# A change to a kernel

A Trainium2 kernel in raw Bass. Each change is traced through the code before it is run; then its result is given, and at the end why.

## The inputs

From the reference program:

~~~python
kernel_name = 'mk_vit_tower_d1_tok_img768_r4_baa32f'
~~~

The reference program's inputs, by name, type and shape:

~~~text
x: float32 [128, 3, 64, 64]
L0_tok_W: float32 [192, 768]
L0_tok_b: float32 [192]
L0_attn_W_attn: float32 [192, 576]
L0_attn_b_attn: float32 [576]
L0_attn_W_proj: float32 [192, 192]
L0_attn_b_proj: float32 [192]
L0_ffn_norm_scale: float32 [192]
L0_ffn_gate_w: float32 [16, 192]
L0_ffn_gate_b: float32 [16]
L0_ffn_mlp1_w: float32 [16, 768, 192]
L0_ffn_mlp1_b: float32 [16, 768]
L0_ffn_mlp2_w: float32 [16, 192, 384]
L0_ffn_mlp2_b: float32 [16, 192]
~~~

## The kernel

This version passes the check below. Parts that the changes do not touch are left out, as marked.

~~~python
import math
from contextlib import ExitStack
import numpy as np
import concourse.bass as bass
from concourse import mybir
ALU = mybir.AluOpType
ACT = mybir.ActivationFunctionType
AX_X = mybir.AxisListType.X
F32 = mybir.dt.float32
BF16 = mybir.dt.bfloat16
I32 = mybir.dt.int32
U32 = mybir.dt.uint32
P = 128
TOKENS = 2048
TILES = TOKENS // P
# ... lines 16 to 97 left out
def build(nc, x, consts, w_tok, b_tok, w_qkv, b_qkv, w_proj, nscale, w_gate, b_gate,
          w1, b1, w2, b2, out):
    routed = nc.dram_tensor("routed_rows", (SPARE + P, ROW), F32, kind="Internal").ap()
    with ExitStack() as ctx:
# ... lines 102 to 228 left out
        names = ("embedded h0_ready stats1_ready mv1_ready ve1_ready rstd1_ready xn_ready xn_turned xnT_ready "
                 "qk_done v_done rope_c_ready rope_s_ready qk_ready v_ready q_turned k_turned qT_ready k_spread_ready scores_done "
                 "half_s_ready sc1_ready rmax_ready sc2_ready prob_ready rsum_ready rinv_done rinv_ready p_pair_ready pT_ready "
                 "p_spread_ready pv_done yT_ready proj_done h1_ready stats2_ready mv2_ready "
# ... lines 233 to 288 left out
        def slots_of(pair, n):
            if pair is None:
# ... lines 291 to 373 left out
        def _(pe):
            mm, turn = nc.tensor.matmul, nc.tensor.transpose
            def bank_free(*owed):
                for name, count in owed:
                    wait(pe, s[name], count)
# ... lines 379 to 416 left out
            def project(t):
                pe.wait_ge(s["yT_ready"], t + 1)
                for c in range(YCH):
                    last = mm(ps_p, yT[:, c, :], wproj_sb[:, c, :], start=(c == 0), stop=(c == YCH - 1))
                last.then_inc(s["proj_done"], 1)
# ... lines 422 to 473 left out
                first_whole(j, buf, True, (0,))
            def first_end(j, buf):
                pe.wait_ge(r["rT_ready"], 4)
                first_whole(j, buf, True, (1,))
                first_rest(j, buf, False).then_inc(r["first_done"], 1)
            def second_layer(j, buf, expert):
                pe.wait_ge(r["act_ready"], j + 1)
                wait(pe, r["y_out_ready"], j - 1)
                for c in range(ICH):
                    last = mm(ps_yo[buf % 2], act_sb[buf % 4][:, c, :],
                              w2_sb[:, bass.ds(expert, 1), c, :].rearrange("p a f -> p (a f)"),
                              start=(c == 0), stop=(c == ICH - 1))
                last.then_inc(r["experts_done"], 1)
            def expert_of(j):
                return pe.value_load(table_i[0:1, 0, bass.ds(j, 1)], min_val=0, max_val=EXPERTS - 1)
            def turn_early(pair):
                for j in (2 * pair, 2 * pair + 1):
                    pe.wait_ge(rows_in[j], 16)
                    for c in range(2):
                        a = c * (DIM - P)
                        last = turn(ps_rT_early[j % 4][:, c, :], rows[j][:, a:a + P], ident)
                    last.then_inc(r["rows_turned"], 1)
            def second_early(j):
                second_layer(j, j, expert_of(j))
            pe.wait_ge(wtok_in, 16)
            def drain_ranks(t):
                bank_free(("place_ready", t), ("rope_s_ready", TILES))
                rank(t)
            def drain_weights(t):
                bank_free(("combT_ready", t), ("tT_ready", t + 2) if t < TILES - 3 else ("sc1_ready", TILES))
                turn_weights(t)
            def drain_project(t):
                bank_free(("h1_ready", t), ("v_ready", TILES))
                project(t)
            def drain_turn(t):
                bank_free(("tT_ready", t), ("xnT_ready", TILES), ("combT_ready", min(t - 1, TILES - 3)))
                turn_halves(t, ps_tT, packet[t % PACKETS], "t_row_ready", "t_turned")
            def drain_gate(t):
                bank_free(("top_i_ready", t), ("qT_ready", TILES))
                gate(t)
            def drain_bias(t):
                bank_free(("base_full", t), ("h0_ready", TILES))
                if t >= TILES - 3:
                    bank_free(("tT_ready", t + 2))
                experts_bias(t)
            def drain_values(t):
                bank_free(("yT_ready", t), ("place_ready", TILES - 5))
                values(t, t % 2)
            def drain(n):
                last = TILES - 1
                if n == TILES + 1:
                    bank_free(("qT_ready", last), ("top_i_ready", last - 3))
                    turn_halves(last, ps_qT, qk[:, 0:DIM], "qk_ready", "q_turned")
                    bank_free(("k_spread_ready", last))
                    turn_halves(last, ps_kT, qk[:, DIM:2 * DIM], "qk_ready", "k_turned")
# ... lines 529 to 566 stand in the diff
                    return drain(n)
                par = n % 2
                if 1 < n < FILLING:
                    bank_free(("h0_ready", n))
                    embed(n, par, 16 * (n // 2 + 1))
                if tile(1) is not None:
                    bank_free(("xnT_ready", seen(1, 1)), ("tT_ready", seen(5, 1)))
                    turn_halves(tile(1), ps_xT, xn, "xn_ready", "xn_turned")
                if tile(2) is not None:
                    bank_free(("qT_ready", seen(2, 1)), ("top_i_ready", seen(5, 1)))
                    turn_halves(tile(2), ps_qT, qk[:, 0:DIM], "qk_ready", "q_turned")
                    bank_free(("k_spread_ready", seen(2, 1)))
                    turn_halves(tile(2), ps_kT, qk[:, DIM:2 * DIM], "qk_ready", "k_turned")
                if tile(5) is not None:
                    bank_free(("tT_ready", seen(5, 1)), ("xnT_ready", seen(1)))
# ... lines 582 to 590 stand in the diff
                if tile(6) is not None:
                    bank_free(("place_ready", seen(6, 1)), ("yT_ready", seen(3, 1)))
                    if tile(6) >= TILES - 2:
                        bank_free(("h1_ready", TILES))
                    rank(tile(6))
                    if tile(6) == TILES - 1:
                        mm(ps_cnt_late, ones_bf[:], chosen[:], start=True, stop=False)
                        mm(ps_cnt_late, ones_bf[:], chosen_before[:], start=False, stop=True).then_inc(counted, 1)
                    bank_free(("combT_ready", seen(6, 1)), ("sc1_ready", seen(2, 1)))
                    turn_weights(tile(6))
                if tile(4) is not None:
                    bank_free(("h1_ready", seen(4, 1)), ("v_ready", seen(1, 1)))
                    project(tile(4))
                if tile(0) is not None and n >= FILLING:
                    t = tile(0)
                    bank_free(("h0_ready", seen(0, 1)), ("base_full", seen(6, 1)))
                    embed(t, par, 16 * (t // 2 + 1))
                if n == 0:
                    embed(0, 0, 16)
                    bank_free(("h0_ready", 1))
                    embed(1, 1, 16)
                    pe.wait_ge(consts_in, 16)
                    pe.wait_ge(wqkv_in, 32)
                    pe.wait_ge(setup_pool, 3)
                    pe.wait_ge(setup_act, 2)
                if n == 2:
                    pe.wait_ge(wsmall_in, 16 * 6)
                    pe.wait_ge(setup_dve, 3)
# ... lines 619 to 624 stand in the diff
                if tile(6) is not None:
                    bank_free(("base_full", seen(6, 1)), ("h0_ready", seen(0)))
                    if tile(6) >= TILES - 3:
                        bank_free(("tT_ready", seen(5)))
                    if tile(6) == TILES - 1:
                        first_end(0, 0)
                        bank_free(("top_i_ready", TILES))
                        first_layer(1, 1, False)
                    experts_bias(tile(6))
                if tile(1) is not None:
                    bank_free(("v_ready", seen(1, 1)), ("h1_ready", seen(4)))
                    v_product(tile(1))
                if tile(3) is not None:
                    bank_free(("yT_ready", seen(3, 1)), ("place_ready", seen(6)))
                    values(tile(3), (n - 3) % 2)
                if n == TILES + 4:
                    bank_free(("place_ready", TILES - 2), ("base_full", TILES - 3))
                    first_begin(0, 0)
            unrolled(STAGES, TILES, step)
            first_layer(2, 2, True)
            first_layer(3, 3, False)
            pe.wait_ge(s["combT_ready"], TILES)
            pe.wait_ge(table_step, TABLE_STEPS)
            for i, a in enumerate((0, 1, 2, 10)):
                mm(ps_tab[:, i * FINAL:(i + 1) * FINAL], of_tile[0:FINAL, a:a + 1], ident[0:FINAL, 0:FINAL],
                   start=True, stop=True)
            mm(ps_valid, of_tile[0:FINAL, 3:4].to_broadcast([FINAL, P]), ident[0:FINAL, 0:FINAL],
               start=True, stop=True).then_inc(table_turned, 1)
            pe.wait_ge(s["base_full"], TILES)
            second_early(0)
            pe.wait_ge(r["rT_ready"], 2)
            turn_early(2)
            first_layer(4, 4, True)
            pe.wait_ge(table_ready, 1)
            pe.wait_ge(pad_to_ready, 1)
            second_early(1)
            first_layer(5, 5, False)
            for j in range(2, EARLY):
                second_early(j)
            pe.wait_ge(s["row_i_ready"], TILES)
            for j in (EARLY, EARLY + 1):
                turn_rows(j, j, 16)
            def r_step(pair, seen, n):
                for i, (j, buf) in enumerate(slots_of(pair(1), n - 1)):
                    first_layer(j, buf, i == 0)
                if isinstance(pair(2), int) and pair(2) < EARLY_PAIRS:
                    experts = []
                else:
                    experts = [expert_of(j) for j, buf in slots_of(pair(2), n - 2)]
                for j, buf in slots_of(pair(0), n):
                    turn_rows(j, buf, 16 * (j // NX + 1) if isinstance(j, int) else (j - buf) * (16 // NX) + 16)
                for (j, buf), expert in zip(slots_of(pair(2), n - 2), experts):
                    second_layer(j, buf, expert)
            pipeline(pe, R_STAGES, R_PAIRS, r_step, NX // 2, SLOTS // 2, EARLY_PAIRS + 1)
        @block.scalar
        def _(act):
            def copy(dst, src):
                return nc.scalar.activation(dst, src, ACT.Copy)
            for tile_T in (xnT, tT):
                act.wait_ge(setup_pool, 1)
                copy(tile_T[HALF:HALF + 1, 1, :], ones_bf[HALF:HALF + 1, :]).then_inc(setup_act, 1)
            def move(t, dst, src, done, free, ready):
                act.wait_ge(s[done], t + 1)
                wait(act, s[free], t)
                copy(dst, src).then_inc(s[ready], 1)
            def spread_keys(t):
                act.wait_ge(s["k_turned"], t + 1)
                wait(act, s["scores_done"], t)
                for h in range(HH):
                    last = nc.scalar.activation(
                        k_spread[:, :, :, h], ps_kT.rearrange("p c (j i k) -> p c j i k", j=PAIRS, i=2),
                        ACT.Copy, scale=const("head", HALF)[:, h:h + 1])
                last.then_inc(s["k_spread_ready"], 1)
            def spread_probs(t):
                act.wait_ge(s["pT_ready"], t + 1)
                wait(act, s["pv_done"], t)
                for j in range(PAIRS):
                    a = j * GROUP
                    last = copy(p_spread[a:a + GROUP, :, a:a + GROUP], pT[a:a + GROUP])
                last.then_inc(s["p_spread_ready"], 1)
            def gate(j, buf):
                b = buf % 2
                act.wait_ge(r["first_done"], j + 1)
                wait(act, r["act_ready"], j - 1)
                for c in range(ICH):
                    a = c * P
                    last = nc.scalar.activation(gate_act[b][:, a:a + P], ps_glu[b][:, a:a + P], ACT.Silu,
                                                bias=weights_of(j, buf)[:, GLU_B + c:GLU_B + c + 1], scale=ALPHA)
                last.then_inc(r["gate_ready"], 1)
            def copy_w1(j, buf, expert):
                over = j - 2 if isinstance(j, int) and j < EARLY else j - 1
                wait(act, r["first_done"], over)
                wait(act, r["gate_ready"], over)
                wait(act, r["lin_ready"], over)
                copy(weights_of(j, buf)[:], w1_sb[:, bass.ds(expert, 1), :].rearrange("p a f -> p (a f)")
                     ).then_inc(r["w1_ready"], 1)
            def turned_rows(j, buf):
                act.wait_ge(r["rows_turned"], j + 1)
                copy(rT[buf % 2][:], ps_rT[buf % 2]).then_inc(r["rT_ready"], 1)
            def note_weight(j, buf, expert):
                wait(act, r["y_out_ready"], j - NX + 1)
                nc.scalar.activation(row_w[:, buf:buf + 1], rows[buf][:, bass.ds(expert + W_AT, 1)], ACT.Copy,
                                     scale=1.0 / ALPHA).then_inc(r["noted"], 1)
            def expert_of(j):
                return act.value_load(table_i[0:1, 0, bass.ds(j, 1)], min_val=0, max_val=EXPERTS - 1)
            early = {}
            def turned_early(pair):
                for j in (2 * pair, 2 * pair + 1):
# ... lines 733 to 744 stand in the diff
                    move(tile(2), qT[:], ps_qT, "q_turned", "scores_done", "qT_ready")
                    t = tile(2)
                    act.wait_ge(s["v_done"], t + 1)
                    wait(act, s["pv_done"], t - 1)
                    copy(v_sb[:, t % 2, 0:DIM], ps_v).then_inc(s["v_ready"], 1)
                last = TILES - 1
                def turn_t():
                    if tile(5) is not None:
                        move(tile(5), tT[0:HALF], ps_tT, "t_turned", "gated", "tT_ready")
                def turn_y(t):
                    move(t, yT[:], ps_yT, "pv_done", "proj_done", "yT_ready")
                def turn_comb():
                    if tile(6) is not None:
                        move(tile(6), combT[:], turned_weights_of(tile(6)), "comb_turned", "b2_done", "combT_ready")
                if n <= TILES:
                    turn_t()
                    if tile(4) is not None:
                        turn_y(tile(4))
                    if tile(2) is not None:
                        spread_keys(tile(2))
                    turn_comb()
                    if tile(3) is not None:
# ... lines 767 to 790 stand in the diff
                    act.wait_ge(s["gain_ready"], t + 1)
                    wait(act, s["t_row_ready"], t)
                    nc.scalar.activation(normed[:], h1[:], ACT.Identity, bias=shift[:, 0:1], scale=roots[:, 0:1]
# ... lines 794 to 799 stand in the diff
                    act.wait_ge(experts_in, 16 * LOADS_E * EXPERTS)
                    for j in range(2):
                        early[j] = expert_of(j)
                        copy_w1(j, j, early[j])
                if tile(5) is not None:
                    t = tile(5)
                    act.wait_ge(s["top_d_ready"], t + 1)
                    wait(act, s["top_w_ready"], t)
                    nc.scalar.activation(top_e[:], top_d[:], ACT.Exp, accum_out=esum[:]).then_inc(s["top_e_ready"], 1)
# ... lines 809 to 814 stand in the diff
            unrolled(STAGES, TILES, step)
            gate(0, 0)
            copy_w1(3, 3, early[3])
            gate(1, 1)
            copy_w1(4, 4, early[4])
            gate(2, 2)
            copy_w1(5, 5, early[5])
            turned_early(2)
            gate(3, 3)
            for j in range(EARLY):
                note_weight(j, j, early[j])
            gate(4, 4)
            gate(5, 5)
            act.wait_ge(table_ready, 1)
            new = [(j, j) for j in (EARLY, EARLY + 1)]
            experts = [expert_of(j) for j, buf in new]
            for at, e in zip(new, experts):
                copy_w1(*at, e)
            for at in new:
                turned_rows(*at)
            for at, e in zip(new, experts):
                note_weight(*at, e)
            def r_step(pair, seen, n):
                new, old = slots_of(pair(0), n), slots_of(pair(1), n - 1)
                experts = [act.value_load(table_i[0:1, 0, bass.ds(j, 1)], min_val=0, max_val=EXPERTS - 1)
                           for j, buf in new]
                for at in old[0:1]:
                    gate(*at)
                for at, e in list(zip(new, experts))[0:1 if old else 2]:
                    copy_w1(*at, e)
                for at in new:
                    turned_rows(*at)
                for at in old[1:2]:
                    gate(*at)
                if old:
                    for at, e in list(zip(new, experts))[1:2]:
                        copy_w1(*at, e)
                for at, e in zip(new, experts):
                    note_weight(*at, e)
            pipeline(act, R_STAGES, R_PAIRS, r_step, NX // 2, SLOTS // 2, EARLY_PAIRS + 1)
        @block.vector
        def _(dve):
            V = nc.vector
            V.memset(chosen_before[:], 0.0).then_inc(s["chosen_before_ready"], 1)
            dve.wait_ge(setup_pool, 3)
            dve.wait_ge(consts_in, 16)
            V.tensor_copy(before_bf[:], const("before")).then_inc(setup_dve, 1)
            V.tensor_copy(head_i[:], const("heads"))
            V.tensor_copy(token_i[:], const("token")).then_inc(setup_dve, 1)
            pke = [P, TOPK, EXPERTS]
            phk = [P, HEADS, SEQ]
            def h0_of(t):
                return h0[:, bass.ds(t, 1), :].rearrange("p a d -> p (a d)")
            def scale_norm():
                dve.wait_ge(wsmall_in, 16 * 6)
# ... lines 870 to 904 left out
            def score_first(t):
# ... lines 906 to 910 left out
            def score_second(t):
# ... lines 912 to 915 left out
            def score_max(t):
                dve.wait_ge(s["sc1_ready"], t + 1)
                V.tensor_reduce(rmax[:], sc1[:], AX_X, ALU.max).then_inc(s["rmax_ready"], 1)
            def score_minus_max(t):
# ... lines 920 to 923 left out
            def prob_sum(t):
                dve.wait_ge(s["prob_ready"], t + 1)
                V.tensor_reduce(rsum[:], prob[:], AX_X, ALU.add).then_inc(s["rsum_ready"], 1)
            def prob_inverse(t):
                dve.wait_ge(s["rsum_ready"], t + 1)
                V.reciprocal(rinv[:], rsum[:]).then_inc(s["rinv_done"], 1)
            def prob_inverse_own(t):
                dve.wait_ge(s["rinv_done"], t + 1)
                wait(dve, s["p_pair_ready"], 2 * t)
                V.tensor_tensor(rinv_own[:], rinv[:].unsqueeze(1).to_broadcast([P, 2, HEADS]),
                                const("odd").unsqueeze(2).to_broadcast([P, 2, HEADS]), ALU.mult
                                ).then_inc(s["rinv_ready"], 1)
            def normalise(t):
                dve.wait_ge(s["rinv_ready"], t + 1)
                for i in range(2):
                    V.tensor_tensor(p_pair[:, :, i], prob[:], rinv_own[:, i].unsqueeze(2).to_broadcast(phk), ALU.mult
                                    ).then_inc(s["p_pair_ready"], 1)
            def turn_probs(t):
                dve.wait_ge(s["p_pair_ready"], 2 * (t + 1))
                wait(dve, s["p_spread_ready"], t)
                V.transpose(pT[:].rearrange("p h q -> p (h q)"), p_pair[:].rearrange("p h i k -> p (h i k)")
                            ).then_inc(s["pT_ready"], 1)
            def attn_add(t):
                dve.wait_ge(s["proj_done"], t + 1)
                wait(dve, s["base_ready"], t)
                wait(dve, s["normed_ready"], t)
                V.tensor_tensor(h1[:], ps_p, h0_of(t), ALU.add).then_inc(s["h1_ready"], 1)
            def attn_stats(t):
                dve.wait_ge(s["h1_ready"], t + 1)
                alone(dve)
                V.bn_stats(stats2[:], h1[:]).then_inc(s["stats2_ready"], 1)
            def attn_aggr(t):
                dve.wait_ge(s["stats2_ready"], t + 1)
                alone(dve)
                V.bn_aggr(mv2[:], stats2[:]).then_inc(s["mv2_ready"], 1)
            def norm2(t):
                dve.wait_ge(s["normed_ready"], t + 1)
                wait(dve, scattered[t % PACKETS], rows_out(t, t % PACKETS))
                V.tensor_tensor(packet[t % PACKETS][:, 0:DIM], normed[:], nscale_bc[:], ALU.mult
                                ).then_inc(s["t_row_ready"], 1)
# ... lines 964 to 999 left out
                V.tensor_copy(packet[t % PACKETS][:, ID_AT:ID_AT + 1].bitcast(I32), token_i[:, t:t + 1]
                              ).then_inc(s["token_ready"], 1)
            def place_all(t):
                dve.wait_ge(s["ranked"], t + 1)
                if isinstance(t, int) and t == TILES - 1:
                    dve.wait_ge(counted, 1)
                V.tensor_tensor(place[:], ranks_of(t), const("region"), ALU.add).then_inc(s["place_ready"], 1)
                V.tensor_tensor(chosen_before[:], chosen_before[:], chosen[:], ALU.add
                                ).then_inc(s["chosen_before_ready"], 1)
            def place_chosen(t):
                dve.wait_ge(s["place_ready"], t + 1)
                V.tensor_tensor(onehot_r[:], onehot[:], place[:].unsqueeze(1).to_broadcast(pke), ALU.mult
                                ).then_inc(s["onehot_r_ready"], 1)
            def place_sum(t):
                buf = t % PACKETS
                dve.wait_ge(s["onehot_r_ready"], t + 1)
                wait(dve, scattered[buf], rows_out(t, buf))
                with nc.allow_low_precision("row numbers are whole"):
                    V.tensor_reduce(row_i[buf][:], onehot_r[:], AX_X, ALU.add).then_inc(s["row_i_ready"], 1)
            def add_bias(t):
                dve.wait_ge(s["b2_done"], t + 1)
                dve.wait_ge(s["base_ready"], t + 1)
                bt = base[:, bass.ds(t, 1), :].rearrange("p a d -> p (a d)")
                V.tensor_tensor(bt, bt, bias_of(t), ALU.add).then_inc(s["base_full"], 1)
            def linear(j, buf):
                b = buf % 2
                dve.wait_ge(r["first_done"], j + 1)
                wait(dve, r["act_ready"], j - 1)
                V.tensor_tensor(lin[b].rearrange("p (c t) -> p c t", c=ICH),
                                ps_lin[b][:, 0:INNER].rearrange("p (c t) -> p c t", c=ICH),
                                weights_of(j, buf)[:, LIN_B:LIN_B + ICH].unsqueeze(2).to_broadcast([P, ICH, P]), ALU.add
                                ).then_inc(r["lin_ready"], 1)
                dve.wait_ge(r["lin_ready"], j + 1)
                V.tensor_scalar(lin[b], lin[b], 1.0 + LIMIT, 1.0 - LIMIT, ALU.min, ALU.max
                                ).then_inc(r["clip_ready"], 1)
            def product(j, buf):
                b = buf % 2
                dve.wait_ge(r["clip_ready"], j + 1)
                dve.wait_ge(r["gate_ready"], j + 1)
                wait(dve, r["experts_done"], j - 3)
                V.scalar_tensor_tensor(act_sb[buf % 4].rearrange("p c t -> p (c t)"), gate_act[b], SILU_LIMIT, lin[b],
                                       ALU.min, ALU.mult).then_inc(r["act_ready"], 1)
            def weigh(j, buf):
                dve.wait_ge(r["experts_done"], j + 1)
                wait(dve, added[buf % ADDS], owed_to(j - NY, buf))
                dve.wait_ge(r["noted"], j + 1)
                V.scalar_tensor_tensor(row_to[:, buf % NY:buf % NY + 1], rows[buf][:, ID_AT:ID_AT + 1].bitcast(I32),
                                       float(TOKENS - 1), pad_to[:, bass.ds(j, 1)], ALU.min, ALU.max
                                       ).then_inc(r["row_to_ready"], 1)
                V.tensor_scalar(y_out[buf % NY], ps_yo[buf % 2], row_w[:, buf:buf + 1], None, ALU.mult
                                ).then_inc(r["y_out_ready"], 1)
            early_made = [0]
            def etab(needs, op, *args):
                if needs:
                    dve.wait_ge(early_step, needs)
# ... lines 1055 to 1065 stand in the diff
                etab(3, V.tensor_scalar, fjump[:], full[:], -float(P), float(REGION), ALU.mult, ALU.add)
                etab(4, V.tensor_scalar, fpassed[:], fend[:], const("tile_e"), None, ALU.is_le)
                etab(4, V.tensor_scalar, fends_at[:], fend[:], const("next_e"), None, ALU.is_equal)
                etab(4, V.tensor_scalar, capped[:, 1:EXPERTS + 1], fend[:], float(EARLY), float(P), ALU.min, ALU.mult)
                assert early_made[0] == EARLY_SOON
            def early_table():
                etab(6, V.tensor_tensor, fjumped[:], fpassed[:], fjump[:], ALU.mult)
                etab(6, V.tensor_reduce, e_column[4], fpassed[:], AX_X, ALU.add)
                etab(7, V.tensor_reduce, e_column[7], fends_at[:], AX_X, ALU.max)
                etab(8, V.tensor_tensor, taken[:, 0:EXPERTS], capped[:, 1:EXPERTS + 1], capped[:, 0:EXPERTS], ALU.subtract)
                etab(9, V.tensor_reduce, e_column[5], fjumped[:], AX_X, ALU.add)
                etab(10, V.tensor_scalar, e_column[0], e_column[4], float(EXPERTS - 1), None, ALU.min)
                etab(11, V.scalar_tensor_tensor, e_column[2], e_column[7], 16.0, const("owed_e"), ALU.mult, ALU.add)
                etab(13, V.tensor_tensor, e_column[1], e_column[5], const("spot_e"), ALU.add)
                etab(15, V.tensor_scalar, e_column[3], e_column[2], -16.0, None, ALU.add)
                etab(14, V.tensor_copy, pad_to[:, 0:EARLY], zero_row[:, 0:EARLY])
                assert early_made[0] == EARLY_STEPS
            def early_done():
                dve.wait_ge(early_turned, 1)
                V.tensor_copy(table_i[:, :, 0:EARLY], ps_etab.rearrange("p (a j) -> p a j", a=4)).then_inc(early_ready, 1)
            def first_biases():
                dve.wait_ge(b1_turned, 1)
                dve.wait_ge(experts_in, 16 * LOADS_E * EXPERTS)
                b1_now = ps_b1.rearrange("p (e g c) -> p e g c", e=EXPERTS, g=2)
                V.tensor_scalar(w1_sb[:, :, GLU_B:GLU_B + ICH], b1_now[:, :, 0], ALPHA, None, ALU.mult).then_inc(setup_dve, 1)
                V.tensor_scalar(w1_sb[:, :, LIN_B:LIN_B + ICH], b1_now[:, :, 1], 1.0, None, ALU.add).then_inc(setup_dve, 1)
            def step(tile, seen, n):
# ... lines 1093 to 1116 stand in the diff
                    at(6, place_chosen)
# ... lines 1118 to 1140 stand in the diff
                at(5, top_max)
# ... lines 1142 to 1154 stand in the diff
                    at(6, add_bias)
            unrolled(STAGES, TILES, step)
            made = [0]
            def tab(needs, op, *args):
                if needs:
                    dve.wait_ge(table_step, needs)
                op(*args).then_inc(table_step, 1)
                made[0] += 1
            column = [of_tile[:, i:i + 1] for i in range(11)]
            pee = [P, EXPERTS, EXPERTS]
            linear(0, 0)
            dve.wait_ge(counted, 1)
            tab(0, V.scalar_tensor_tensor, cnt_i[:], ps_cnt_late, float(P - 1), taken[:, 0:EXPERTS], ALU.add, ALU.subtract)
            tab(0, V.tensor_tensor, cnt[:, 0:EXPERTS], ps_cnt_late, taken[:, 0:EXPERTS], ALU.subtract)
            tab(1, V.tensor_scalar, cnt_i2[:], cnt_i[:], P.bit_length() - 1, None, ALU.logical_shift_right)
            tab(2, V.tensor_tensor, key[:], cnt[:, 0:EXPERTS], const("tie"), ALU.add)
            tab(3, V.tensor_copy, ntile[:], cnt_i2[:])
            tab(4, V.tensor_tensor, above, key[:].unsqueeze(1).to_broadcast(pee), key[:].unsqueeze(2).to_broadcast(pee), ALU.is_ge)
            tab(6, V.tensor_tensor, above_n, above, ntile[:].unsqueeze(1).to_broadcast(pee), ALU.mult)
            tab(7, V.tensor_reduce, tend[:], above_n, AX_X, ALU.add)
            tab(8, V.tensor_tensor, first[:], tend[:], ntile[:], ALU.subtract)
            tab(8, V.tensor_scalar, passed[:], tend[:], const("tile"), None, ALU.is_le)
            tab(8, V.tensor_scalar, ends_at[:], tend[:], const("next"), None, ALU.is_equal)
            tab(9, V.tensor_scalar, begun[:], first[:], const("tile"), None, ALU.is_le)
            tab(9, V.tensor_scalar, inside[:], first[:], -float(P), const("past"), ALU.mult, ALU.subtract)
            tab(12, V.tensor_tensor, mine[:], begun[:], passed[:], ALU.subtract)
            tab(13, V.scalar_tensor_tensor, at_row[:], inside[:], -float(P), const("region"), ALU.add, ALU.add)
            tab(13, V.tensor_tensor, left[:], cnt[:, 0:EXPERTS], inside[:], ALU.subtract)
            linear(1, 1)
            product(0, 0)
            tab(15, V.tensor_tensor, at_row[:], at_row[:], taken[:, 0:EXPERTS], ALU.add)
            tab(17, V.tensor_tensor, at_mine[:], at_row[:], mine[:], ALU.mult)
            tab(17, V.tensor_tensor, lefts[:], left[:], mine[:], ALU.mult)
            tab(17, V.tensor_tensor, numbers[:], const("expert"), mine[:], ALU.mult)
            tab(11, V.tensor_reduce, column[7], ends_at[:], AX_X, ALU.max)
            tab(14, V.tensor_reduce, column[5], mine[:], AX_X, ALU.add)
            tab(18, V.tensor_reduce, column[4], at_mine[:], AX_X, ALU.add)
            tab(19, V.tensor_reduce, column[3], lefts[:], AX_X, ALU.add)
            tab(20, V.tensor_reduce, column[0], numbers[:], AX_X, ALU.add)
            tab(22, V.scalar_tensor_tensor, column[9], column[5], 0.5, column[7], ALU.is_lt, ALU.max)
            tab(24, V.scalar_tensor_tensor, column[1], column[3], float(P), column[4], ALU.min, ALU.add)
            tab(26, V.scalar_tensor_tensor, column[2], column[9], 16.0, const("owed"), ALU.mult, ALU.add)
            tab(28, V.tensor_scalar, column[10], column[2], -16.0, None, ALU.add)
            assert made[0] == TABLE_STEPS
            add_bias(TILES - 1)
            product(1, 1)
            dve.wait_ge(table_turned, 1)
            V.tensor_copy(table_i[:, :, EARLY:SLOTS], ps_tab.rearrange("p (a j) -> p a j", a=4)).then_inc(table_ready, 1)
            V.tensor_scalar(pad_to[:, EARLY:SLOTS], ps_valid, const("row"), const("pad"), ALU.is_lt, ALU.mult
                            ).then_inc(pad_to_ready, 1)
            linear(2, 2)
            product(2, 2)
            linear(3, 3)
            weigh(0, 0)
            product(3, 3)
# ... lines 1210 to 1226 left out
        def _(pool):
# ... lines 1228 to 1277 left out
            def normalise(t):
                pool.wait_ge(s["rinv_ready"], t + 1)
                wait(pool, s["pT_ready"], t)
                for i in range(2):
                    G.tensor_tensor(p_pair[:, :, i], prob[:], rinv_own[:, i].unsqueeze(2).to_broadcast(
                        [P, HEADS, SEQ]), ALU.mult).then_inc(s["p_pair_ready"], 1)
            def step(tile, seen, n):
                late, now = n - STAGES, n - STAGES + 1
                drained = n > TILES + 2
                if tile(3) is not None and n < TILES:
                    normalise(tile(3))
                if 0 <= late and not drained:
                    scatter(late, 2, TOPK)
                if tile(4) is not None:
                    attn_roots(tile(4))
                if tile(0) is not None:
# ... lines 1294 to 1307 left out
            def r_step(tile, seen, n):
                if tile(2) is not None:
# ... lines 1310 to 1375 left out
~~~

## The check

Each version is built for the chip and then run in the instruction-level simulator with its race detector on. The run must end, and the outputs must be finite and agree with the reference within bounds. A version can fail by a data race, a semaphore race, a deadlock, NaN or inf, wrong values, a read of memory that it has not written, or a refusal by the build. The simulator fills memory that was never written with NaN and refuses most reads of bytes that still belong to an earlier tile.

## Change 1, to the kernel above

~~~diff
--- before.py
+++ after.py
@@ -529,38 +529,38 @@
                     drain_turn(last - 3)
                     drain_ranks(last - 4)
                     drain_project(last - 2)
-                    drain_gate(last - 3)
                     drain_weights(last - 4)
                     bank_free(("sc1_ready", last), ("combT_ready", last - 4))
                     scores(last)
+                    drain_gate(last - 3)
                     pe.wait_ge(early_step, 1)
                     drain_values(last - 1)
                     drain_bias(last - 4)
                 elif n == TILES + 2:
+                    drain_project(last - 1)
                     drain_turn(last - 2)
                     drain_ranks(last - 3)
-                    drain_project(last - 1)
                     bank_free(("k_spread_ready", TILES))
                     turn(ps_b1, b1_sb[:], ident[0:2 * ICH * EXPERTS, 0:2 * ICH * EXPERTS]).then_inc(b1_turned, 1)
+                    drain_values(last)
+                    drain_weights(last - 3)
                     pe.wait_ge(early_step, EARLY_STEPS)
                     for i in range(4):
                         turned = mm(ps_etab[:, i * EARLY:(i + 1) * EARLY], of_early[0:EARLY, i:i + 1],
                                     ident[0:EARLY, 0:EARLY], start=True, stop=True)
                     turned.then_inc(early_turned, 1)
-                    drain_values(last)
-                    drain_weights(last - 3)
                     drain_project(last)
                     drain_gate(last - 2)
                     drain_bias(last - 3)
                 else:
                     drain_turn(last - 1)
+                    drain_gate(last - 1)
                     drain_ranks(last - 2)
                     drain_weights(last - 2)
                     pe.wait_ge(early_ready, 1)
                     pe.wait_ge(setup_dve, 5)
                     pe.wait_ge(experts_in, 16 * LOADS_E * EXPERTS)
                     turn_early(0)
-                    drain_gate(last - 1)
                     drain_bias(last - 2)
             def step(tile, seen, n):
                 if TILES < n < TILES + 4:
@@ -582,9 +582,6 @@
                     if tile(5) == TILES - 1:
                         bank_free(("base_full", TILES - 2), ("combT_ready", TILES - 3))
                     turn_halves(tile(5), ps_tT, packet[tile(5) % PACKETS], "t_row_ready", "t_turned")
-                    if tile(5) == TILES - 1:
-                        bank_free(("yT_ready", TILES))
-                        turn_early(1)
                 if tile(1) is not None:
                     bank_free(("rope_s_ready", seen(1, 1)))
                     qk_product(tile(1))
@@ -619,6 +616,9 @@
                 if tile(5) is not None:
                     bank_free(("top_i_ready", seen(5, 1)), ("qT_ready", seen(2)))
                     gate(tile(5))
+                    if tile(5) == TILES - 1:
+                        bank_free(("yT_ready", TILES))
+                        turn_early(1)
                 if tile(2) is not None:
                     bank_free(("sc1_ready", seen(2, 1)), ("combT_ready", seen(6)))
                     scores(tile(2))
@@ -733,12 +733,13 @@
                     act.wait_ge(r["rows_turned"], 2 * pair + 2)
                     copy(rows_of(j, j), ps_rT_early[j % 4]).then_inc(r["rT_ready"], 1)
             def step(tile, seen, n):
-                if tile(3) is not None:
-                    t = tile(3)
+                def raise_scores(t):
                     act.wait_ge(s["sc2_ready"], t + 1)
                     wait(act, s["p_pair_ready"], 2 * t)
                     wait(act, s["rsum_ready"], t)
                     nc.scalar.activation(prob[:], sc2[:], ACT.Exp).then_inc(s["prob_ready"], 1)
+                if tile(3) is not None and n != TILES + 2:
+                    raise_scores(tile(3))
                 if tile(1) is not None:
                     move(tile(1), xnT[0:HALF], ps_xT, "xn_turned", "v_done", "xnT_ready")
                 if tile(2) is not None:
@@ -767,24 +768,19 @@
                         spread_probs(tile(3))
                 elif n == TILES + 1:
                     turn_y(last - 2)
+                    spread_keys(last)
                     turn_t()
-                    spread_keys(last)
                     spread_probs(last - 1)
                     turn_comb()
+                    raise_scores(last)
+                    turn_y(last - 1)
                 elif n == TILES + 2:
-                    turn_y(last - 1)
                     turn_t()
-                    spread_probs(last)
                     turn_y(last)
-                    turn_comb()
                 else:
                     turn_t()
-                    turn_comb()
                     if n == TILES + 4:
-                        act.wait_ge(s["proj_done"], TILES)
-                        turned_early(1)
-                        early[2] = expert_of(2)
-                        copy_w1(2, 2, early[2])
+                        turn_comb()
                 if tile(4) is not None:
                     t = tile(4)
                     act.wait_ge(s["shift_ready"], t + 1)
@@ -794,6 +790,10 @@
                                          ).then_inc(s["normed_ready"], 1)
                     nc.scalar.activation(h0[:, t, :], h1[:], ACT.Identity, bias=shift[:, 1:2], scale=gain[:]
                                          ).then_inc(s["base_ready"], 1)
+                if n == TILES + 1:
+                    spread_probs(last)
+                if n in (TILES + 2, TILES + 3):
+                    turn_comb()
                 if n == TILES + 2:
                     act.wait_ge(early_ready, 1)
                     act.wait_ge(setup_dve, 5)
@@ -809,6 +809,10 @@
                 if n == TILES + 3:
                     turned_early(0)
                 if n == TILES + 4:
+                    act.wait_ge(s["proj_done"], TILES)
+                    turned_early(1)
+                    early[2] = expert_of(2)
+                    copy_w1(2, 2, early[2])
                     nc.scalar.activation(spare_w[:], spare_w[:], ACT.Silu)
                     for j in range(3, EARLY):
                         early[j] = expert_of(j)
@@ -1055,11 +1059,12 @@
                 op(*args).then_inc(early_step, 1)
                 early_made[0] += 1
             e_column = [of_early[:, i:i + 1] for i in range(8)]
-            def early_counts():
+            def early_read():
                 dve.wait_ge(early_counted, 1)
                 dve.wait_ge(s["ranked"], EARLY_TILES + 2)
                 dve.wait_ge(s["yT_ready"], TILES - 2)
                 etab(0, V.tensor_scalar, full_i[:], ps_full, 0.0, None, ALU.add)
+            def early_counts():
                 etab(1, V.tensor_scalar, full_i2[:], full_i[:], P.bit_length() - 1, None, ALU.logical_shift_right)
                 etab(2, V.tensor_copy, full[:], full_i2[:])
                 etab(3, V.tensor_tensor_scan, fend[:], ones_f[:], full[:], 0.0, ALU.mult, ALU.add)
@@ -1093,24 +1098,52 @@
                 def at(stage, work, *buf):
                     if tile(stage) is not None:
                         work(tile(stage), *buf)
+                def attend(t):
+                    attn_add(t)
+                    attn_stats(t)
+                    attn_aggr(t)
+                def finish_probs(t):
+                    prob_sum(t)
+                    prob_inverse(t)
+                    prob_inverse_own(t)
+                    normalise(t)
+                    turn_probs(t)
                 if n < FILLING:
                     at(0, embed_add)
                     at(0, embed_stats)
                     at(0, embed_aggr)
+                if n == TILES + 2:
+                    attend(TILES - 2)
                 at(6, mark_experts)
                 at(6, choose_experts)
-                at(3, prob_sum)
+                if n != TILES + 2:
+                    at(3, prob_sum)
                 at(6, top_weights)
-                at(3, prob_inverse)
-                at(3, prob_inverse_own)
+                if n != TILES + 2:
+                    at(3, prob_inverse)
+                    at(3, prob_inverse_own)
                 at(6, weigh_experts)
-                if n >= TILES:
+                if n in (TILES, TILES + 1):
                     at(3, normalise)
                 at(6, combine)
                 at(6, note_token)
                 at(1, rope_products)
-                at(3, turn_probs)
+                if n != TILES + 2:
+                    at(3, turn_probs)
                 if n == TILES + 1:
+                    early_read()
+                    at(6, place_all)
+                    attend(TILES - 3)
+                    at(2, score_first)
+                    at(2, score_second)
+                    at(2, score_max)
+                    at(2, score_minus_max)
+                    at(6, place_chosen)
+                    at(6, place_sum)
+                    finish_probs(TILES - 1)
+                if n == TILES + 3:
+                    norm2(TILES - 1)
+                if n == TILES + 2:
                     early_counts()
                 if n > TILES + 1:
                     at(6, place_all)
@@ -1118,23 +1151,20 @@
                     at(6, place_sum)
                 if n == TILES + 2:
                     early_table()
-                if n < TILES + 3:
+                if n <= TILES:
                     at(4, attn_add)
                     at(4, attn_stats)
-                    if n < TILES + 2:
-                        at(6, place_all)
+                    at(6, place_all)
                     at(4, attn_aggr)
                 at(1, rope_add)
-                if n < TILES + 2:
+                if n <= TILES:
                     at(6, place_chosen)
                     at(6, place_sum)
                 if n == TILES + 2:
                     early_done()
                     first_biases()
                     at(4, norm2)
-                    attn_add(TILES - 1)
-                    attn_stats(TILES - 1)
-                    attn_aggr(TILES - 1)
+                    attend(TILES - 1)
                 if n >= FILLING:
                     at(0, embed_add)
                     at(0, embed_stats)
@@ -1142,13 +1172,15 @@
                 if n >= FILLING:
                     at(0, embed_aggr)
                 at(5, top_index)
-                at(2, score_first)
-                at(2, score_second)
-                at(2, score_max)
-                if n != TILES + 2:
+                if n <= TILES:
+                    at(2, score_first)
+                    at(2, score_second)
+                    at(2, score_max)
+                if n <= TILES + 1:
                     at(4, norm2)
                 at(0, norm)
-                at(2, score_minus_max)
+                if n <= TILES:
+                    at(2, score_minus_max)
                 if n == 1:
                     scale_norm()
                 if n < TILES + STAGES - 2:
~~~

### Trace

**Step 1. The hunks in order.** TILES = 16, `last` = 15. At step n, `tile(k)` is n−k.
- PE drain, n=17: `drain_gate(12)` moves behind `scores(15)`.
- PE drain, n=18: `drain_project(14)` moves to the front; `drain_values(15)` and `drain_weights(12)` move ahead of the `early_step` wait.
- PE drain, n=19: `drain_gate(14)` moves behind `drain_turn(14)`.
- PE, n=20: `turn_early(1)` with its `yT_ready` 16 wait moves from behind turn(15) to behind gate(15).
- ACT: the Exp becomes `raise_scores`; tile 15's runs at n=17.
- ACT n=17: `spread_keys(15)` goes before `turn_t`, and `raise_scores(15)`, `turn_y(14)` and `spread_probs(15)` are pulled in. `turn_comb` at n=18, 19 goes behind the normed/base block.
- ACT n=20: `turned_early(1)` and `copy_w1(2)` move behind the `top_e` Exp.
- DVE: `early_counts` is split into `early_read` (n=17) and the rest (n=18). At n=17 come attend(13), the four score operations of tile 15, placing of tile 11, and `finish_probs(15)`. At n=18 attend(14) is first. `norm2(15)` moves earlier in n=19.

**Step 2. Is each work item still issued once?** For DVE tile 15: prob_sum, prob_inverse, prob_inverse_own and turn_probs are guarded off by `n != TILES + 2`, normalise by `n in (TILES, TILES + 1)`; each runs in `finish_probs(15)`. Scores for n≤16 stay in place, and tile 15 runs at n=17. attend covers 13 at n=17, then 14 and 15 at n=18. norm2 runs for 13 at n=17, 14 at n=18, 15 at n=19. place_all runs for 11 at n=17, and 12 onward through `n > TILES + 1`. On ACT, turn_y covers 13, 14, 15, and turn_comb covers 11, 12, 13, 14 and then 15 at n=21. The counts agree.

**Step 3. Does n=17 form a cycle?** PE turn(12) needs `t_row_ready` 13, from norm2(12) at n=16. project(13) needs `yT_ready` 14: ACT `turn_y(13)` stands before `spread_keys(15)` and needs `pv_done` 14 and `proj_done` 13, both from n=16. weights(11) needs `tT_ready` 13. ACT reaches `turn_t` after `spread_keys(15)`, whose `k_turned` 16 PE issued before turn(12), and whose `scores_done` 15 is old. scores(15) then needs the keys and qT, both supplied. DVE `early_read` needs `yT_ready` 14 and its rank, and PE has issued rank(11) by then. attend(13) needs `proj_done` 14, present. score_first(15) needs scores(15), which depends on `combine(11)`, earlier on DVE.

ACT raise_scores(15) waits `sc2_ready` 16, `p_pair_ready` 30 and `rsum_ready` 15. DVE's normalise(14) and prob_sum(14) precede. Before it ACT has spread_probs(14), fed by turn_probs(14), and turn_comb(11), fed by weights(11). So DVE's `prob_sum(15)` gets `prob_ready` 16. turn_y(14) needs `pv_done` 15: PE passes gate(12) and `early_step` 1, then values(14). spread_probs(15) needs `pT_ready` 16 and `pv_done` 15. norm2(13) follows the normed block of tile 13, which ACT runs before spread_probs(15). No cycle in the printed lines.

**Step 4. Are the probability buffers overwritten too soon?** normalise(15) writes `p_pair` while the DVE transpose of tile 14 may be reading it; the DVE version has no `pT_ready` wait, and program order alone proves nothing about completion. The chain is indirect: ACT spread_probs(14) waits `pT_ready` 15, then raise_scores(15) issues `prob_ready` 16, and DVE waits for that. Closed by ACT's order. Exp(15) overwrites `prob` only after `wait(act, s["p_pair_ready"], 2 * t)` = 30. pT is protected by `p_spread_ready` 15, p_spread by `pv_done` 15. prob_inverse(15) overwrites rinv after prob_inverse_own(14) signalled `rinv_ready`, waited in normalise(14).

**Step 5. n=18.** DVE attend(14) is first: `proj_done` 15 comes from PE's first item, project(14), needing `yT_ready` 15 (ACT n=17) and `h1_ready` 14. `normed_ready` and `base_ready` 14 come from ACT n=17 through Pool roots(13). turn(13) has `t_row_ready` 14, and `combT_ready` 12. rank(12) needs choose_experts(12), behind attend(14) only. values(15) needs `p_spread_ready` 16, supplied. weights(12) needs `tT_ready` 14 from `turn_t`, first on ACT. Then `early_step` reaches EARLY_STEPS after place_sum(12), whose rank is already issued. DVE `early_done` waits for the ps_etab matmuls that follow.

project(15) needs `yT_ready` 16: ACT `turn_y(15)` is second and needs `pv_done` 16 and `proj_done` 15, both issued. bias(12) needs `combT_ready` 13. ACT does it after the normed block of tile 14, which needs Pool roots and `t_row_ready` 14, and before `early_ready`. No cycle.

**Step 6. The PSUM banks.** The `early_read` of ps_full waits `yT_ready` 14, so ACT's yT reads are over; PE values(14) sits behind `early_step` 1, incremented by that read. The split keeps this fence. ps_b1 and ps_etab are both written by PE before DVE reads either, as `early_turned` precedes `first_biases`. weights(12) waits `tT_ready` 14, and turn(14) waits `combT_ready` 13. gate(12) and gate(14) wait `top_i_ready` 12 and 14 and `qT_ready` 16.

**Step 7. n=19.** norm2(15) now precedes place_all(13). It needs `normed_ready` 16: ACT does turn_t(14), fed by turn(14) with `t_row_ready` 15 from norm2(14), then the block of tile 15, needing Pool roots of mv2 16 from n=18. It also waits `scattered[15 % PACKETS]`. Could that be tile 13, whose row_i is made later in the same step? Only with two packets. PACKETS is in left-out lines, but a packet is written at stage 4, turned at 5, and scattered from stage 6 into the next step, which suggests at least three; with three, tile 12 is meant and its row_i came at n=18. This stays a small risk. combine(13) and choose_experts(13) precede norm2(15), so PE's rank(13) and weights(13) are fed; turn_comb(13) follows.

**Step 8. n=20 and 21.** Formerly ACT read the early rows before `turn_comb(14)`, so bias(14)'s wait on `combT_ready` ordered that read before later PE work; this is lost. Who writes the yT bank next? The `h1_ready` 16 wait puts ranks 14 and 15 in the projection bank, and place_all(15)'s `counted` wait suggests ps_cnt_late is beside them. `first_begin` waits for place and base banks. `first_end` waits `rT_ready` 4, thus for turned_early(1), before more first-layer output. The bank map is left out, so this is inferred from waits.

Is there a cycle? turned_early(1) sits behind top_e(15), needing `top_d_ready` 16, hence gate(15), which PE issues before turn_early(1). It needs `tT_ready` 16, from turn_t(15). `copy_w1` order 0, 1, 2, 3 is kept, so `w1_ready` counts hold.

**Step 9. The stats on DVE.** attend(15) overwrites h1 after `base_ready` 15 and `normed_ready` 15, which also cover stats2 and mv2 through Pool's roots. What `alone(dve)` does is left out.

**Step 10. Weighing.** No certain fault was found. The riskiest new access is normalise(15) writing p_pair soon after the transpose of tile 14, closed by ACT's `act.wait_ge(s["pT_ready"], t + 1)` ahead of the Exp. Residual risks are the unseen PACKETS, Pool order and bank map, where a deadlock or a bank race would show. The forecast is a pass.

Verdict before the run: it passes the check (chance of passing: 80 in 100).

### Result

The version deadlocked.

~~~text
DeadlockException: Deadlock detected!
simulate(): machine quiescent with 9 timeline(s) still parked — deadlock:
  The program has branches, so an instruction said to be still to come may never run.
  Core 0: PE is stuck at I-2713 (Matmult, kernel.py:428): combT_ready (Sem174) is 15 and must be >= 16. Everything found on this core that adds to it has run; ACT I-6028 (Activation, kernel.py:682) is the last in program order.
  Core 0: DVE is stuck at I-9188 (EventSemaphore, just before kernel.py:1027): b2_done (Sem175) is 15 and must be >= 16. PE I-2713 (Matmult, kernel.py:428) would add 1, but PE is stuck at it.
  Core 0: ACT is stuck at I-6110 (EventSemaphore, just before kernel.py:711): r_first_done (Sem215) is 2 and must be >= 3. PE I-2729 (Matmult, kernel.py:463) would add 1, but comes 14 instructions after I-2713, where PE is stuck; 44 more instructions would add to it.
  Core 0: SP is stuck at I-12136 (FusedRegOps, just before kernel.py:326): base_full (Sem176) is 15 and must be >= 16. DVE I-9189 (TensorTensor, kernel.py:1027) would add 1, but comes 1 instruction after I-9188, where DVE is stuck.
  Core 0: PL is stuck at I-10731 (EventSemaphore, just after kernel.py:1283): base_out (Sem108) is 240 and must be >= 256. SP I-471 (DMACopy, kernel.py:326) adds 16 on each pass of its loop, and SP is stuck in that loop at I-12136.
~~~

## Trying a fix

PE's I-2713 needs `combT_ready` 16. The message says that everything adding to it has run and left 15, so an increment was never issued. `turn_comb` acts on `tile(6)`, which is n-6. Counted again, it runs through n=16 for tiles 0 to 10, at n=17 for 11, at n=18 and 19 for 12 and 13, and under `if n == TILES + 4:` at n=20 for 14. Step 2 lists tile 15 at n=21, but there the `else` branch now runs only `turn_t()`. The change's move of `turn_comb()` under that equality dropped it. DVE's `b2_done`, ACT's `r_first_done`, SP's `base_full` and PL's `base_out` all follow from PE's stop. The repair must issue tile 15's copy at n=21, its former place, without doubling tiles 12 and 13.

~~~diff
--- before.py
+++ after.py
@@ -780,5 +780,5 @@
                 else:
                     turn_t()
-                    if n == TILES + 4:
+                    if n >= TILES + 4:
                         turn_comb()
                 if tile(4) is not None:
~~~

The copy for tile 15 brings `combT_ready` to 16. It needs `comb_turned` 16, from `turn_weights(15)`, which PE issues before the stuck bias, and `b2_done` 15, already reached. Tiles 12 and 13 keep their single copy at n=18 and 19. No new write is added beyond the kernel's original one. The remaining risk is a bank race or a wait in the expert stage that the deadlock hid, but the order there is unchanged, so a pass is likely. Chance of passing: 87 in 100.

The patched version passed the check.

The run confirms that the call at n = 21 lets the program end and pass; the patched version was not run on a chip. The patch cures the fault and gives up nothing of the change: the moves at n = 18 and 19 stay. The forecast's "the order there is unchanged" is false of the change: at n = 20 it moved `turned_early(1)` and `copy_w1(2, 2, early[2])` behind the `top_e` Exp. No run tested that hunk alone.

## Why change 1 failed

A wait whose increments are not in the program cannot be met, whatever the engines' order. The code and the message give this rule. The Trainium skill's hang-debugging page names unsatisfiable semaphore waits as a cause of kernel hangs, so a chip would hang too (not run). Before the change the call stood in the open `else`, which gave every tile left over after n = 18 its copy.

The trace in hindsight. Step 2 went wrong: "turn_comb covers 11, 12, 13, 14 and then 15 at n=21". Setting n = 21 against `n == TILES + 4` and `n in (TILES + 2, TILES + 3)` shows both false, and PE's `experts_bias(tile(6))` for `TILES - 1` shows that tile 15 is due there. Step 1 recorded the move at n = 18 and 19 but left out that the remaining call had gained an equality guard. Step 8, headed n=20 and 21, never traced ACT at 21.

Step 8 also has the old order reversed. In the removed lines `turn_comb()` stands before `turned_early(1)`, so `combT_ready` of tile 14 never signalled the end of those reads and no such ordering was lost.

To carry over. When a call in a software pipeline's drain moves from an open branch under narrower guards, list every n up to the last one and match each tile against a guard; then compare the total increments with the largest wait.
